# A change to a kernel

A Trainium2 kernel in Tile for eight cores. Each change is traced through the code before it is run; then its result is given, and at the end why.

## The inputs

From the reference program:

~~~python
kernel_name = 'mk_vit_tower_d1_tok_img1024_r4_4554fd'
~~~

The reference program's inputs, by name, type and shape, before any split over the cores:

~~~text
x: bfloat16 [16, 5, 128, 128]
L0_tok_W: bfloat16 [320, 256]
L0_tok_gamma: bfloat16 [256]
L0_attn_Wq: bfloat16 [256, 1024]
L0_attn_Wk: bfloat16 [256, 1024]
L0_attn_Wv: bfloat16 [256, 1024]
L0_attn_Wg: bfloat16 [256, 1024]
L0_attn_Wa: bfloat16 [256, 16]
L0_attn_ba: bfloat16 [16]
L0_attn_Wo: bfloat16 [1024, 256]
L0_attn_gn_w: bfloat16 [1024]
L0_attn_gn_b: bfloat16 [1024]
L0_ffn_w_router: bfloat16 [256, 8]
L0_ffn_w1: bfloat16 [8, 256, 1024]
L0_ffn_b1: bfloat16 [8, 1024]
L0_ffn_w2: bfloat16 [8, 1024, 256]
L0_ffn_b2: bfloat16 [8, 256]
~~~

## The kernel

This version passes the check below.

~~~python
import contextlib
import ml_dtypes
import numpy as np
from concourse import bass, mybir
AF = mybir.ActivationFunctionType
ALU = mybir.AluOpType
BF = mybir.dt.bfloat16
F32 = mybir.dt.float32
C = 112
def input_shard_spec():
    return {"x": (("core_a", "core_b", "hbm"), None, None, None)}
def kernel(tc, ins, outs):
    nc = tc.nc
    full = lambda a: a[tuple(slice(None) for _ in a.shape)]
    ins = {k: full(a) for k, a in ins.items()}
    out = full(outs[0])
    x = ins["x"]
    ii = np.arange(128)
    ident_np = np.eye(128, dtype=np.float32)
    bones_np = np.kron(np.eye(2, dtype=np.float32), np.full((64, 64), 1.0 / 128, np.float32))
    icol_np = (1 + ii[:, None]).astype(np.float32)
    mask_np = np.where(ii[:, None] > ii[None, :], np.float32(-1e30), np.float32(0.0))
    tri_np = (ii[:, None] <= ii[None, :]).astype(np.float32)
    iota_np = np.broadcast_to(1 + ii[None, :], (128, 128)).astype(np.float32)
    cf_d = nc.inline_tensor(np.concatenate([ident_np, bones_np, icol_np, np.kron(np.eye(16), np.ones((8, 1)))], axis=1).astype(np.float32), name="cst_f")
    cb_d = nc.inline_tensor(
        np.concatenate([ident_np, mask_np, mask_np, tri_np, iota_np, np.ones((128, 128), np.float32)], axis=1).astype(ml_dtypes.bfloat16),
        name="cst_b",
    )
    with (
        tc.manual_schedule(engines={mybir.EngineType.PE, mybir.EngineType.Activation, mybir.EngineType.DVE, mybir.EngineType.Pool, mybir.EngineType.SP}),
        tc.sbuf_pool(name="const", bufs=1) as cp,
        tc.sbuf_pool(name="wts", bufs=1) as wp,
        tc.sbuf_pool(name="act", bufs=1) as ap,
        tc.sbuf_pool(name="work", bufs=3) as wk,
        tc.tile_pool(name="dram", bufs=2, space=bass.MemoryType.DRAM) as dp,
        tc.psum_pool(name="psA", bufs=3) as psA,
        tc.psum_pool(name="psC", bufs=1) as psC,
        contextlib.ExitStack() as late,
    ):
        psB_cm = tc.psum_pool(name="psB", bufs=2)
        psB = psB_cm.__enter__()
        pd = {}
        def switch_psum():
            psB_cm.__exit__(None, None, None)
            pd["D"] = late.enter_context(tc.psum_pool(name="psD", bufs=2, reuse_waits="tile"))
        xt = ap.tile([80, 2, 2048], BF, name="xt", tag="th")
        wt = wp.tile([80, 4, 256], BF, name="wt")
        cb = cp.tile([128, 768], BF, name="cb")
        cf = cp.tile([128, 273], F32, name="cf")
        gam = cp.tile([128, 256], BF, name="gam")
        warm = cp.tile([128, 512], BF, name="warm")
        nc.vector.memset(warm[:], 0.0)
        engs = [nc.sync, nc.scalar]
        wsrc = ins["L0_tok_W"].rearrange("(ci j) d -> ci j d", j=8)
        def load_x(b, c, g, eng):
            src = x[b, c].rearrange("(hp i) w -> i hp w", i=8)
            dst = xt[g * 40 + c * 8 : g * 40 + c * 8 + 8, b].rearrange("p (hp w) -> p hp w", w=128)
            eng.dma_start(out=dst[:, :, 0 : 128 - g], in_=src[:, :, g:128])
        nc.gpsimd.dma_start(out=gam[:], in_=ins["L0_tok_gamma"].unsqueeze(0).to_broadcast([128, 256]))
        for g in range(2):
            nc.gpsimd.dma_start(out=wt[g * 40 : g * 40 + 40], in_=wsrc[:, g::2, :])
        for b in range(2):
            for c in range(5):
                for g in range(2):
                    load_x(b, c, g, nc.gpsimd if b == 1 and c == 4 else (nc.sync, nc.scalar)[g])
        nc.scalar.dma_start(out=cb[:], in_=cb_d[:, :])
        wa = wp.tile([128, 2, 32], BF, name="wa")
        nc.vector.memset(wa[:], 0.0)
        nc.sync.dma_start(out=wa[:, :, 0:16], in_=ins["L0_attn_Wa"].rearrange("(k p) n -> p k n", p=128))
        ba_p = cp.tile([1, 32], BF, name="ba_p")
        nc.vector.memset(ba_p[:], 0.0)
        nc.sync.dma_start(out=ba_p[:, 0:16], in_=ins["L0_attn_ba"].unsqueeze(0))
        nc.scalar.dma_start(out=cf[:], in_=cf_d[:, :])
        vec = cp.tile([80, 128], BF, name="vec")
        nc.scalar.dma_start(out=vec[0:64, :], in_=ins["L0_ffn_b1"].rearrange("e (m p) -> (e m) p", p=128))
        nc.scalar.dma_start(out=vec[64:72, :], in_=ins["L0_attn_gn_w"].rearrange("(m p) -> m p", p=128))
        nc.scalar.dma_start(out=vec[72:80, :], in_=ins["L0_attn_gn_b"].rearrange("(m p) -> m p", p=128))
        wr_b = cp.tile([128, 2, 8], BF, name="wr_b")
        nc.scalar.dma_start(out=wr_b[:], in_=ins["L0_ffn_w_router"].rearrange("(k p) n -> p k n", p=128))
        b2_b = cp.tile([8, 256], BF, name="b2_b")
        nc.scalar.dma_start(out=b2_b[:], in_=ins["L0_ffn_b2"][:, :])
        wq = {}
        for nm in ("Wq", "Wk", "Wv", "Wg"):
            wq[nm] = wp.tile([128, 2, 1024], BF, name="w_" + nm)
            nc.sync.dma_start(out=wq[nm][:], in_=ins["L0_attn_" + nm].rearrange("(k p) n -> p k n", p=128))
        wo = wp.tile([128, 8, 256], BF, name="wo")
        w1 = wp.tile([128, 8, 2, 1024], BF, name="w1")
        w2 = wp.tile([128, 8, 8, 256], BF, name="w2")
        def load_late():
            nc.sync.dma_start(out=wo[:], in_=ins["L0_attn_Wo"].rearrange("(m p) n -> p m n", p=128))
            for e in range(8):
                nc.sync.dma_start(out=w1[:, e], in_=ins["L0_ffn_w1"][e].rearrange("(k p) n -> p k n", p=128))
                nc.sync.dma_start(out=w2[:, e], in_=ins["L0_ffn_w2"][e].rearrange("(m p) n -> p m n", p=128))
        identf, bones, icol, hmask = cf[:, 0:128], cf[:, 128:256], cf[:, 256:257], cf[:, 257:273]
        identb, maskb, tri = cb[:, 0:128], cb[:, 128:384].rearrange("p (a c) -> p a c", a=2), cb[:, 384:512]
        iota, onesb = cb[:, 512 : 512 + C], cb[:, 640:768]
        nhalf = cp.tile([128, 8], F32, name="nhalf")
        nc.gpsimd.memset(nhalf[:], -0.5)
        LR = ap.tile([128, 2, 2, 256], BF, name="LR")
        pc6 = ap.tile([64, 8, 2, 256], BF, name="pc6", tag="oT")
        nc.vector.memset(pc6[:, 0:6], 1.0)
        nc.vector.memset(pc6[:, 6:8], 0.0)
        ones = cp.tile([64, 256], F32, name="ones")
        nc.vector.memset(ones[:], 1.0)
        gnw = cp.tile([128, 2, 8], F32, name="gnw")
        b1f = cp.tile([128, 8, 8], F32, name="b1f")
        wrf = cp.tile([128, 2, 8], F32, name="wrf")
        def prep_vec():
            vps = psA.tile([128, 80], BF, name="vps", tag="ps")
            nc.tensor.transpose(vps[:], vec[:], identb[0:80, 0:80])
            nc.vector.tensor_copy(b1f[:].rearrange("p e m -> p (e m)"), vps[:, 0:64])
            nc.vector.tensor_scalar_mul(gnw[:].rearrange("p a m -> p (a m)"), vps[:, 64:80], 0.5)
        h = ap.tile([128, 4, 256], F32, name="h")
        xnT = ap.tile([128, 2, 512], BF, name="xnT")
        qk = ap.tile([128, 8, 2, 512], BF, name="qk")
        v = ap.tile([128, 4, 1024], BF, name="v")
        th = ap.tile([128, 8, 512], BF, name="th")
        oT = ap.tile([128, 8, 512], BF, name="oT", tag="oT")
        D = [ap.tile([128, 16, 384], BF, name=f"D{b}") for b in range(2)]
        def rstd(dst, var):
            nc.gpsimd.tensor_tensor(dst, var, nhalf[:, 0:1], ALU.pow)
        def center_router():
            cps = psA.tile([128, 8], F32, name="cps", tag="ps")
            for k in range(2):
                nc.tensor.matmul(cps[:], onesb, wr_b[:, k, :], start=(k == 0), stop=(k == 1))
            for k in range(2):
                nc.vector.scalar_tensor_tensor(wrf[:, k, :], cps[:], -1.0 / 256, wr_b[:, k, :], ALU.mult, ALU.add)
        def warm_pe(n):
            wps = psC.tile([128, 512], F32, name="wmp", tag="acc")
            for _ in range(n):
                nc.tensor.matmul(wps[:], warm[:, 0:128], warm[:], start=True, stop=True)
        emb = {}
        def embed_mm(b):
            e2_ps = psB.tile([128, 2, 512], F32, name="e_ps", tag="psb")
            for i in range(2):
                for s in range(4):
                    nc.tensor.matmul(e2_ps[:, i, 0:256], xt[:, b, i * 1024 + 2 * s : i * 1024 + 2 * s + 1017 : 8], wt[:, s, :], start=(s == 0), stop=(s == 3))
            emb[b] = e2_ps
        def embed_st(b):
            st = wk.tile([128, 2, 6], F32, name="st", bufs=2)
            for i in range(2):
                nc.vector.bn_stats(st[:, i], emb[b][:, i, 0:256])
            emb[b] = emb[b], st
        def embed_front(b):
            e2_ps, st = emb[b]
            mv = wk.tile([128, 2, 2], F32, name="mv", bufs=2)
            ve = wk.tile([128, 2], F32, name="ve", bufs=2)
            us = []
            for i in range(2):
                nc.vector.bn_aggr(mv[:, i], st[:, i])
            for i in range(2):
                u = wk.tile([128, 256], F32, name="u", tag="u", bufs=4)
                us.append(u)
                nc.vector.scalar_tensor_tensor(u[:], e2_ps[:, i, 0:256], mv[:, i, 0:1], gam[:], ALU.subtract, ALU.mult)
            nc.vector.tensor_scalar_add(ve[:], mv[:, :, 1], 1e-5)
            st2 = wk.tile([128, 2, 6], F32, name="st2", bufs=2)
            mv2 = wk.tile([128, 2, 2], F32, name="mv2", bufs=2)
            w_ = wk.tile([128, 2], F32, name="w_", bufs=2)
            for i in range(2):
                nc.vector.bn_stats(st2[:, i], us[i][:])
            for i in range(2):
                nc.vector.bn_aggr(mv2[:, i], st2[:, i])
            nc.vector.scalar_tensor_tensor(w_[:], ve[:], 1e-5, mv2[:, :, 1], ALU.mult, ALU.add)
            r1 = wk.tile([128, 2], F32, name="r1", bufs=2)
            s2 = wk.tile([128, 2], F32, name="s2", bufs=2)
            nc.gpsimd.tensor_tensor(s2[:], w_[:], nhalf[:, 0:2], ALU.pow)
            nc.gpsimd.tensor_tensor(r1[:], ve[:], nhalf[:, 0:2], ALU.pow)
            emb[b] = us, mv2, s2, r1
        def embed_back(b):
            us, mv2, s2, r1 = emb[b]
            xns = []
            for i in range(2):
                xn = wk.tile([128, 256], BF, name="xn")
                xns.append(xn)
                nc.vector.tensor_scalar(xn[:], us[i][:], mv2[:, i, 0:1], s2[:, i : i + 1], ALU.subtract, ALU.mult)
            x_ps = psA.tile([128, 2, 2, 128], BF, name="x_ps", tag="ps")
            for i in range(2):
                for k in range(2):
                    nc.tensor.transpose(x_ps[:, k, i, :], xns[i][:, k * 128 : k * 128 + 128], identb)
            (nc.scalar.copy if b == 0 else nc.vector.tensor_copy)(xnT[:, :, b * 256 : b * 256 + 256], x_ps[:].rearrange("p k i c -> p k (i c)"))
            for i in range(2):
                nc.gpsimd.tensor_scalar_mul(h[:, 2 * b + i, :], us[i][:], r1[:, i : i + 1])
        def decay_prep():
            a_ps = psA.tile([64, 256], F32, name="a_ps", tag="ps")
            for b in range(2):
                for k in range(2):
                    nc.tensor.matmul(a_ps[32 * b : 32 * b + 32, :], wa[:, k, :], xnT[:, k, b * 256 : b * 256 + 256], start=(k == 0), stop=False)
                nc.tensor.matmul(a_ps[32 * b : 32 * b + 32, :], ba_p[:], cb[0:1, 640:768].unsqueeze(1).to_broadcast([1, 2, 128]), start=False, stop=True)
            sp = wk.tile([64, 256], F32, name="sp", bufs=1)
            nc.scalar.activation(sp[:], a_ps[:], AF.Softplus)
            return sp
        def decay_chain(sp):
            cum = wk.tile([64, 256], F32, name="cum", bufs=1)
            nc.vector.tensor_tensor_scan(cum[:], ones[:], sp[:], 0.0, ALU.mult, ALU.add)
            res = wk.tile([64, 256], F32, name="res", bufs=1)
            nc.vector.tensor_copy(pc6[:, 0, 0], cum[:])
            nc.vector.tensor_tensor(res[:], cum[:], pc6[:, 0, 0], ALU.subtract)
            nc.vector.tensor_copy(pc6[:, 1, 0], res[:])
            nc.vector.tensor_tensor(res[:], res[:], pc6[:, 1, 0], ALU.subtract)
            nc.vector.tensor_copy(pc6[:, 2, 0], res[:])
            nc.vector.tensor_scalar_mul(pc6[:, 3:6, 1], pc6[:, 0:3, 0], -1.0)
            scr = dp.tile([2, 16, 8, 2, 256], BF, name="scr")
            for b in range(2):
                nc.sync.dma_start(out=scr[b], in_=pc6[32 * b : 32 * b + 16])
                nc.sync.dma_start(out=LR[:, b].rearrange("p l x -> p (l x)"), in_=scr[b].rearrange("h k l x -> (h k) (l x)"))
        Lh = {}
        def l_build(b, i, eng):
            Lh[b, i] = wk.tile([128, 2, 256], BF, name="Lh", bufs=8)
            for j in range(2):
                eng.tensor_scalar_mul(Lh[b, i][:, j, :], LR[:, b, 0, :], hmask[:, 2 * i + j : 2 * i + j + 1])
        def qk_mm(b, mp):
            bs = slice(b * 256, b * 256 + 256)
            p = psB.tile([128, 2, 512], F32, name="qk_ps", tag="psb")
            for j in range(2):
                m = 2 * mp + j
                for i, nm in enumerate(("Wq", "Wk")):
                    for k in range(2):
                        nc.tensor.matmul(p[:, j, i * 256 : i * 256 + 256], wq[nm][:, k, m * 128 : m * 128 + 128], xnT[:, k, bs], start=(k == 0), stop=(k == 1))
            nc.scalar.activation(qk[:, 2 * mp : 2 * mp + 2, :, bs], p[:].rearrange("p j (i x) -> p j i x", i=2), AF.Silu)
        def v_mm(t, hf, eng=None):
            p = psA.tile([128, 512], F32, name="v_ps", tag="ps")
            for k in range(2):
                nc.tensor.matmul(p[:], xnT[:, k, t * 128 : t * 128 + 128], wq["Wv"][:, k, hf * 512 : hf * 512 + 512], start=(k == 0), stop=(k == 1))
            (nc.scalar.copy if eng else nc.vector.tensor_copy)(v[:, t, hf * 512 : hf * 512 + 512], p[:])
        def g_mm(b, m):
            bs = slice(b * 256, b * 256 + 256)
            p = psA.tile([128, 512], F32, name="g_ps", tag="ps")
            for k in range(2):
                nc.tensor.matmul(p[:, 0:256], wq["Wg"][:, k, m * 128 : m * 128 + 128], xnT[:, k, bs], start=(k == 0), stop=(k == 1))
            nc.scalar.activation(th[:, m, bs], p[:, 0:256], AF.Tanh, scale=0.5)
            if b == 0:
                nc.gpsimd.tensor_scalar_add(th[:, m, bs], th[:, m, bs], 1.0)
        def d_pair(b, i):
            dps = [psA.tile([128, 512], F32, name="dps", tag="ps") for _ in range(2)]
            for j in range(2):
                dg = dps[j][:].rearrange("p (a c) -> p a c", c=256)[:, :, 0:128]
                Lt, Rt = Lh[b, i][:, j], LR[:, b, 1]
                nc.tensor.matmul(dg, identb, maskb, start=True, stop=False, skip_group_check=True)
                nc.tensor.matmul(dps[j][:, 0:256], Lt[:, 0:128], Rt[:, 0:256], start=False, stop=False, skip_group_check=True)
                nc.tensor.matmul(dps[j][:, 256:384], Lt[:, 128:256], Rt[:, 128:256], start=False, stop=True, skip_group_check=True)
            for j in range(2):
                nc.scalar.activation(D[b][:, 2 * i + j, :], dps[j][:, 0:384], AF.Exp)
        ost = {}
        As, Sp = {}, {}
        def att_s0(b, m):
            bs = slice(b * 256, b * 256 + 256)
            if m == 0:
                ost[b] = wk.tile([128, 8, 6], F32, name="ost", bufs=2)
            if b == 0:
                sps2 = psB.tile([128, 2, 512], F32, name="sps", tag="psb")
                sps = [sps2[:, 0], sps2[:, 1], sps2]
            else:
                sps = [pd["D"].tile([128, 512], F32, name="sps1", tag="pse") for _ in range(2)]
            for hh in range(2):
                ps_ = slice(64 * hh, 64 * hh + 64)
                q_ = qk[ps_, m, 0, bs]
                k_ = qk[ps_, m, 1, bs]
                nc.tensor.matmul(sps[hh][:, 0:256], k_[:, 0:128], q_, start=True, stop=True)
                nc.tensor.matmul(sps[hh][:, 256:384], k_[:, 128:256], q_[:, 128:256], start=True, stop=True)
            As[b, m] = sps
        def att_s(b, m):
            att_s0(b, m)
            att_a(b, m)
        def att_a(b, m, hs=(0, 1)):
            if 0 in hs:
                Sp[b, m] = As[b, m]
                As[b, m] = wk.tile([128, 2, 384], BF, name="A", bufs=4)
            sps, A = Sp[b, m], As[b, m]
            if b == 0:
                nc.vector.tensor_tensor(A[:], sps[2][:, :, 0:384], D[b][:, 2 * m : 2 * m + 2, :], ALU.mult)
            else:
                for hh in hs:
                    nc.vector.tensor_tensor(A[:, hh], sps[hh][:, 0:384], D[b][:, 2 * m + hh, :], ALU.mult)
        def att_o(b, m, st=True):
            bs = slice(b * 256, b * 256 + 256)
            A = As[b, m]
            ops = (psC if b == 0 else psA).tile([128, 512], F32, name="ops", tag="acc" if b == 0 else "ps")
            for hh in range(2):
                hd = 2 * m + hh
                po = slice(64 * hh, 64 * hh + 64)
                nc.tensor.matmul(ops[po, 0:256], v[:, 2 * b, hd * 64 : hd * 64 + 64], A[:, hh, 0:256], start=True, stop=False, skip_group_check=True)
                nc.tensor.matmul(ops[po, 128:256], v[:, 2 * b + 1, hd * 64 : hd * 64 + 64], A[:, hh, 256:384], start=False, stop=True, skip_group_check=True)
            nc.scalar.copy(oT[:, m, bs], ops[:, 0:256])
            if st:
                att_t(b, m)
        def att_t(b, m):
            nc.vector.bn_stats(ost[b][:, m, :], oT[:, m, b * 256 : b * 256 + 256])
        gn_st = {}
        def gn_a(b, g):
            bs = slice(b * 256, b * 256 + 256)
            ms = slice(4 * g, 4 * g + 4)
            o3 = ost[b][:, ms].rearrange("p m (e s) -> p e m s", s=3)
            Y = wk.tile([128, 2, 4, 2], F32, name="Y", bufs=2)
            nc.vector.tensor_copy(Y[:, :, :, 0], o3[:, :, :, 1])
            msq = wk.tile([128, 2, 4], F32, name="msq", bufs=2)
            nc.vector.tensor_tensor(msq[:], o3[:, :, :, 1], o3[:, :, :, 1], ALU.mult)
            nc.vector.scalar_tensor_tensor(Y[:, :, :, 1], o3[:, :, :, 2], 1.0 / 128, msq[:], ALU.mult, ALU.add)
            gn_st[b, g] = Y
        def gn_b(b, g):
            Y = gn_st[b, g]
            gps = psA.tile([128, 4, 2], F32, name="gps", tag="ps")
            for e in range(2):
                nc.tensor.matmul(gps[:].rearrange("p m s -> p (m s)"), bones, Y[:, e].rearrange("p m s -> p (m s)"), start=(e == 0), stop=(e == 1))
            gm = wk.tile([128, 4, 2], F32, name="gm", bufs=2)
            nc.vector.tensor_copy(gm[:], gps[:])
            gv = wk.tile([128, 4], F32, name="gv", bufs=2)
            nc.vector.tensor_tensor(gv[:], gm[:, :, 0], gm[:, :, 0], ALU.mult)
            nc.vector.scalar_tensor_tensor(gv[:], gm[:, :, 1], 1e-5, gv[:], ALU.add, ALU.subtract)
            gr = wk.tile([128, 4], F32, name="gr", bufs=2)
            nc.gpsimd.tensor_tensor(gr[:], gv[:], nhalf[:, 0:4], ALU.pow)
            gn_st[b, g] = gm, gr
        def gn_c(b, g):
            ms = slice(4 * g, 4 * g + 4)
            gm, gr = gn_st[b, g]
            gs = wk.tile([128, 4], F32, name="gs", bufs=2)
            nc.vector.tensor_tensor(gs[:], gr[:], gnw[:, 0, ms], ALU.mult)
            gb = wk.tile([128, 4], F32, name="gb", bufs=2)
            nc.vector.tensor_tensor(gb[:], gm[:, :, 0], gs[:], ALU.mult)
            nc.vector.tensor_tensor(gb[:], gnw[:, 1, ms], gb[:], ALU.subtract)
            gn_st[b, g] = gs, gb
        def gn_m(b, g, i, act=False):
            bs = slice(b * 256, b * 256 + 256)
            gs, gb = gn_st[b, g]
            m = 4 * g + i
            on = wk.tile([128, 256], BF, name="on")
            if act:
                nc.scalar.activation(on[:], oT[:, m, bs], AF.Identity, bias=gb[:, i : i + 1], scale=gs[:, i : i + 1])
            else:
                nc.vector.tensor_scalar(on[:], oT[:, m, bs], gs[:, i : i + 1], gb[:, i : i + 1], ALU.mult, ALU.add)
            ons[b, m] = on
        def gn_g(b, g, i):
            bs = slice(b * 256, b * 256 + 256)
            m = 4 * g + i
            if b == 0:
                nc.vector.tensor_tensor(oT[:, m, bs], th[:, m, bs], ons[b, m][:], ALU.mult)
            else:
                nc.vector.scalar_tensor_tensor(oT[:, m, bs], th[:, m, bs], 1.0, ons[b, m][:], ALU.add, ALU.mult)
        ons = {}
        def gn_ms(b, g, r, acts=()):
            for i in r:
                gn_m(b, g, i, i in acts)
                if i - 1 in r:
                    gn_g(b, g, i - 1)
            gn_g(b, g, r[-1])
        x2 = ap.tile([128, 4, 256], BF, name="x2")
        wgt = ap.tile([128, 4, 8], BF, name="wgt")
        sel = ap.tile([128, 4, 8], BF, name="sel")
        pm = ap.tile([128, 4, 8], F32, name="pm")
        pmb = ap.tile([128, 4, 8], BF, name="pmb")
        rt = {}
        def router_wo(b, g):
            if g == 0:
                rt[b] = pd["D"].tile([128, 2, 256], F32, name="wo_ps", tag="psd" if b == 0 else "pse")
            p = rt[b]
            for m in range(4 * g, 4 * g + 4):
                for i in range(2):
                    t = 2 * b + i
                    nc.tensor.matmul(p[:, i], oT[:, m, t * 128 : t * 128 + 128], wo[:, m, :], start=(m == 0 and i == 0), stop=(m == 7), skip_group_check=True)
        rr = {}
        def r_a(b):
            p = rt[b]
            st = wk.tile([128, 2, 6], F32, name="st", bufs=2)
            xp = psA.tile([128, 2, 2, 128], F32, name="xp", tag="ps")
            for i in range(2):
                t = 2 * b + i
                nc.vector.tensor_tensor(h[:, t, :], p[:, i], h[:, t, :], ALU.add)
            for i in range(2):
                for k in range(2):
                    nc.tensor.transpose(xp[:, i, k, :], h[:, 2 * b + i, k * 128 : k * 128 + 128], identf)
            mv = wk.tile([128, 2, 2], F32, name="mv", bufs=2)
            ve = wk.tile([128, 2], F32, name="ve", bufs=2)
            xT0 = wk.tile([128, 2, 128], F32, name="xT0", bufs=1)
            xT1 = wk.tile([128, 2, 128], F32, name="xT1", bufs=1)
            nc.scalar.copy(xT0[:], xp[:, 0])
            for i in range(2):
                nc.vector.bn_stats(st[:, i], h[:, 2 * b + i, :])
            nc.vector.tensor_copy(xT1[:], xp[:, 1])
            for i in range(2):
                nc.vector.bn_aggr(mv[:, i], st[:, i])
            nc.vector.tensor_scalar_add(ve[:], mv[:, :, 1], 1e-5)
            r1 = wk.tile([128, 2], F32, name="r1", bufs=2)
            nc.gpsimd.tensor_tensor(r1[:], ve[:], nhalf[:, 0:2], ALU.pow)
            rr[b] = mv, r1, (xT0, xT1)
        def r_b(b):
            mv, r1, xTf = rr[b]
            lp = psA.tile([128, 2, 8], F32, name="lp", tag="ps")
            for i in range(2):
                for k in range(2):
                    nc.tensor.matmul(lp[:, i], xTf[i][:, k, :], wrf[:, k, :], start=(k == 0), stop=(k == 1))
            rr[b] = mv, r1, lp
        def r_c(b):
            mv, r1, lp = rr[b]
            ts = slice(2 * b, 2 * b + 2)
            lg = lp
            mx = wk.tile([128, 2, 8], F32, name="mx", bufs=1)
            for i in range(2):
                nc.vector.max(mx[:, i], lg[:, i])
            dd = wk.tile([128, 2, 8], F32, name="dd", bufs=1)
            nc.vector.tensor_tensor(dd[:], lg[:], mx[:, :, 0:1].to_broadcast([128, 2, 8]), ALU.subtract)
            nc.vector.memset(mx[:, :, 2:8], 3e38)
            rep = wk.tile([128, 2, 8], F32, name="rep", bufs=1)
            for i in range(2):
                nc.vector.match_replace(rep[:, i], mx[:, i], lg[:, i], 3.2e38)
            nc.vector.tensor_tensor(sel[:, ts, :], rep[:], lg[:], ALU.not_equal)
            nmr = wk.tile([128, 2], F32, name="nmr", bufs=1)
            nc.vector.scalar_tensor_tensor(nmr[:], mv[:, :, 0], -1.0, r1[:], ALU.mult, ALU.mult)
            nc.scalar.activation(x2[:, 2 * b, :], h[:, 2 * b, :], AF.Identity, bias=nmr[:, 0:1], scale=r1[:, 0:1])
            nc.gpsimd.tensor_scalar(x2[:, 2 * b + 1, :], h[:, 2 * b + 1, :], mv[:, 1, 0:1], r1[:, 1:2], ALU.subtract, ALU.mult)
            nc.vector.tensor_tensor(dd[:], dd[:], r1[:].unsqueeze(2).to_broadcast([128, 2, 8]), ALU.mult)
            tt = wk.tile([128, 2, 8], F32, name="tt", bufs=1)
            nc.scalar.activation(tt[:], dd[:], AF.Tanh, scale=0.5)
            rt[b] = tt
        def r_d(b):
            ts = slice(2 * b, 2 * b + 2)
            pp = psA.tile([128, 2, 8], F32, name="pp", tag="ps")
            nc.tensor.matmul(pp[:, 0], tri, sel[:, 2 * b, :], start=True, stop=True)
            nc.tensor.matmul(pp[:, 1], tri, sel[:, 2 * b + 1, :], start=True, stop=False)
            nc.tensor.matmul(pp[:, 1], onesb, sel[:, 2 * b, :], start=False, stop=True)
            nc.vector.tensor_tensor(pm[:, ts, :], pp[:], sel[:, ts, :], ALU.mult)
            P[b] = ap.tile([128, 2, 8, C], BF, name="P", tag=f"D{b}")
            ex_p(b, 0, nc.vector)
            for e in range(1, 8):
                ex_p(b, e, nc.vector if e == 1 else nc.gpsimd)
            nc.vector.tensor_copy(pmb[:, ts, :], pm[:, ts, :])
        def router_weights(b):
            ts = slice(2 * b, 2 * b + 2)
            tt = rt[b]
            dn = wk.tile([128, 2, 8], F32, name="dn", bufs=1)
            nc.vector.tensor_scalar(dn[:], tt[:], -1.0, 1.0, ALU.mult, ALU.add)
            nc.vector.reciprocal(dn[:], dn[:])
            ex = wk.tile([128, 2, 8], F32, name="ex", bufs=1)
            se = wk.tile([128, 2], F32, name="se", bufs=1)
            nc.vector.scalar_tensor_tensor(ex[:], tt[:], 1.0, dn[:], ALU.add, ALU.mult)
            nc.vector.tensor_reduce(se[:], ex[:], mybir.AxisListType.X, ALU.add)
            nc.vector.reciprocal(se[:], se[:])
            nc.vector.tensor_tensor(ex[:], ex[:], sel[:, ts, :], ALU.mult)
            nc.vector.tensor_tensor(wgt[:, ts, :], ex[:], se[:].unsqueeze(2).to_broadcast([128, 2, 8]), ALU.mult)
        P, PT, acc, wsl = {}, {}, {}, {}
        def dispatch(b):
            acc[b] = psC.tile([128, 512], F32, name="acc", tag="acc")[:].rearrange("p (t d) -> p t d", t=2)
            wps = psA.tile([8, 2, 128], BF, name="wps", tag="ps")
            for tt in range(2):
                nc.tensor.transpose(wps[:, tt], wgt[:, 2 * b + tt, :], identb)
            wT = wk.tile([8, 2, 128], BF, name="wT", bufs=2)
            nc.vector.tensor_copy(wT[:], wps[:])
            for tt in range(2):
                nc.tensor.matmul(acc[b][:, tt], wT[:, tt], b2_b[:], start=(tt == 0), stop=False, skip_group_check=True)
        def ex_p(b, e, eng):
            for tt in range(2):
                t = 2 * b + tt
                eng.tensor_scalar(P[b][:, tt, e, :], iota, pm[:, t, e : e + 1], None, ALU.is_equal)
        xg, hT = {}, {}
        def ex_pt(b, e2):
            pb = psA.tile([C, 2, 256], F32, name="pb", tag="ps")
            for j in range(2):
                for tt in range(2):
                    lw = pmb[:, 2 * b + tt, 2 * e2 + j : 2 * e2 + j + 1].to_broadcast([128, C])
                    nc.tensor.matmul(pb[:, j, tt * 128 : tt * 128 + 128], lw, identb, start=True, stop=True)
            PT[b, e2] = wk.tile([C, 2, 256], BF, name="PT", bufs=2)
            nc.vector.tensor_scalar(PT[b, e2][:], pb[:], icol[0:C], None, ALU.is_equal)
        def ex_gather(b, e, act=False):
            gp = psA.tile([128, 2, C], F32, name="gp", tag="ps")
            for k in range(2):
                for tt in range(2):
                    nc.tensor.matmul(gp[:, k], x2[:, 2 * b + tt, k * 128 : k * 128 + 128], P[b][:, tt, e, :], start=(tt == 0), stop=(tt == 1))
            xg[b, e] = wk.tile([128, 2, C], BF, name="xg")
            (nc.scalar.copy if act else nc.vector.tensor_copy)(xg[b, e][:], gp[:])
        def ex_w1(b, e, hf):
            hp = pd["D"].tile([128, 4, 128], F32, name="hp", tag="psd")
            if hf == 0:
                hT[b, e] = wk.tile([128, 8, C], BF, name="hT")
            for m in range(4):
                for k in range(2):
                    c0 = (4 * hf + m) * 128
                    nc.tensor.matmul(hp[:, m, 0:C], w1[:, e, k, c0 : c0 + 128], xg[b, e][:, k], start=(k == 0), stop=(k == 1))
            for m in range(4):
                nc.scalar.activation(hT[b, e][:, 4 * hf + m, :], hp[:, m, 0:C], AF.Gelu_apprx_tanh, bias=b1f[:, e, 4 * hf + m : 4 * hf + m + 1])
        ys = {}
        def ex_w2(b, e):
            yp = psA.tile([C, 512], F32, name="yp", tag="ps")
            for m in range(8):
                nc.tensor.matmul(yp[:, 0:256], hT[b, e][:, m, :], w2[:, e, m, :], start=(m == 0), stop=(m == 7))
            for tt in range(2):
                nc.tensor.matmul(yp[:, 256:257], P[b][:, tt, e, :], wgt[:, 2 * b + tt, e : e + 1], start=(tt == 0), stop=(tt == 1))
            ys[b, e] = wk.tile([C, 256], BF, name="y")
            nc.vector.tensor_scalar(ys[b, e][:], yp[:, 0:256], yp[:, 256:257], None, ALU.mult)
        def ex_scatter(b, e):
            for tt in range(2):
                nc.tensor.matmul(acc[b][:, tt], PT[b, e // 2][:, e % 2, tt * 128 : tt * 128 + 128], ys[b, e][:], start=False, stop=(e == 7), skip_group_check=True)
        def expert_step(b, i, hook=lambda s: None):
            if i < 8:
                if i < 7 and (b, i) != (0, 0):
                    ex_gather(b, i + 1, b == 0 and i < 4)
                ex_w1(b, i, 0)
                hook(0)
                ex_w1(b, i, 1)
            if i < 8 and i % 2 == 0:
                ex_pt(b, i // 2)
            if i >= 2:
                ex_scatter(b, i - 2)
            hook(1)
            if b == 1 and i == 0:
                router_weights(b)
            if 1 <= i <= 8:
                ex_w2(b, i - 1)
            if b == 1 and i == 1:
                dispatch(b)
            hook(2)
        ov = out.rearrange("b s d -> (b s) d").rearrange("(r t p) d -> p r t d", r=8, p=128)
        def finish(b):
            mine = ap.tile([128, 2, 256], BF, name=f"mine{b}")
            nc.vector.tensor_tensor(mine[:], acc[b], h[:, 2 * b : 2 * b + 2, :], ALU.add)
            every = ap.tile([128, 8, 512], BF, name=f"every{b}", tag="qk" if b == 0 else "v")
            with tc.collective(replica_groups=[list(range(8))], shared_outs=[every[:]], sems=1) as cc:
                (recv,) = cc.sems
                cc.remote_dma_broadcast_einops(every[:], mine[:].rearrange("p t d -> p (t d)"), remote_sem=recv, repeat="R p f -> S p R f")
                cc.wait_inc(recv, 16, acquire=[every[:]])
            ev = every[:].rearrange("p r (t d) -> p r t d", t=2)
            for tt in range(2):
                nc.sync.dma_start(out=ov[:, :, 2 * b + tt], in_=ev[:, :, tt])
        warm_pe(11)
        embed_mm(0)
        embed_st(0)
        warm_pe(5)
        embed_mm(1)
        embed_front(0)
        embed_st(1)
        warm_pe(4)
        embed_back(0)
        embed_front(1)
        warm_pe(2)
        qk_mm(0, 0)
        qk_mm(0, 1)
        embed_back(1)
        sp = decay_prep()
        for hf in range(2):
            v_mm(0, hf)
        qk_mm(0, 2)
        qk_mm(0, 3)
        decay_chain(sp)
        load_late()
        for hf in range(2):
            v_mm(1, hf)
        for m in range(4):
            qk_mm(1, m)
        center_router()
        prep_vec()
        for m in range(2):
            g_mm(0, m)
        for hf in range(2):
            v_mm(2, hf)
        for i in range(4):
            l_build(0, i, nc.vector)
        for i in range(10):
            if i < 8:
                if i in (0, 1):
                    g_mm(0, i + 2)
                d_pair(0, i)
            if i < 4:
                l_build(0, i + 4, nc.vector)
            if 1 <= i < 5:
                l_build(1, i - 1, nc.gpsimd)
            if i == 7:
                gn_b(0, 0)
            if 1 <= i < 9:
                att_s(0, i - 1)
            if i >= 6:
                g_mm(0, i - 2)
            if i == 8:
                d_pair(1, 0)
            if i >= 2:
                att_o(0, i - 2)
            if i == 5:
                gn_a(0, 0)
        switch_psum()
        gn_a(0, 1)
        gn_c(0, 0)
        gn_ms(0, 0, range(0, 2))
        d_pair(1, 1)
        gn_b(0, 1)
        l_build(1, 4, nc.gpsimd)
        l_build(1, 5, nc.gpsimd)
        gn_ms(0, 0, range(2, 4))
        d_pair(1, 2)
        d_pair(1, 3)
        l_build(1, 6, nc.vector)
        router_wo(0, 0)
        gn_c(0, 1)
        gn_ms(0, 1, range(0, 4), (1, 3))
        v_mm(3, 0, 1)
        v_mm(3, 1, 1)
        d_pair(1, 4)
        router_wo(0, 1)
        l_build(1, 7, nc.vector)
        g_mm(1, 0)
        r_a(0)
        d_pair(1, 5)
        r_b(0)
        r_c(0)
        d_pair(1, 6)
        r_d(0)
        att_s0(1, 0)
        d_pair(1, 7)
        att_a(1, 0)
        ex_gather(0, 0, True)
        router_weights(0)
        g_mm(1, 1)
        g_mm(1, 2)
        att_s(1, 1)
        ex_gather(0, 1, True)
        dispatch(0)
        def hook0(i):
            def f(s):
                if s == 0:
                    if i < 4:
                        att_o(1, 2 * i, False)
                    if i < 3:
                        att_s(1, 2 * i + 2)
                        att_t(1, 2 * i)
                    if i == 3:
                        att_t(1, 6)
                        gn_a(1, 0)
                    if i == 4:
                        gn_c(1, 0)
                        gn_ms(1, 0, range(0, 2))
                        gn_b(1, 1)
                        gn_ms(1, 0, range(2, 4))
                    if i == 5:
                        router_wo(1, 1)
                        r_a(1)
                    if i == 6:
                        r_c(1)
                if s == 1:
                    if i < 4:
                        att_o(1, 2 * i + 1, False)
                    if i < 3:
                        att_s(1, 2 * i + 3)
                    if i < 4:
                        att_t(1, 2 * i + 1)
                    if i < 2:
                        g_mm(1, 3 + 2 * i)
                        g_mm(1, 4 + 2 * i)
                    if i == 2:
                        g_mm(1, 7)
                    if i == 3:
                        gn_b(1, 0)
                        gn_a(1, 1)
                    if i == 4:
                        router_wo(1, 0)
                        gn_c(1, 1)
                        gn_ms(1, 1, range(0, 4))
                    if i == 5:
                        r_b(1)
                    if i == 6:
                        r_d(1)
            return f
        for i in range(7):
            expert_step(0, i, hook0(i))
        ex_gather(1, 0)
        expert_step(0, 7)
        expert_step(1, 0)
        expert_step(0, 8)
        expert_step(1, 1, lambda s: (expert_step(0, 9), finish(0)) if s == 1 else None)
        for i in range(2, 10):
            expert_step(1, i)
        finish(1)
~~~

## The check

Each version is built for the chip and then run in the instruction-level simulator with its race detector on. The run must end, and the outputs must be finite and agree with the reference within bounds. A version can fail by a data race, a semaphore race, a deadlock, NaN or inf, wrong values, a read of memory that it has not written, or a refusal by the build. The simulator fills memory that was never written with NaN and refuses most reads of bytes that still belong to an earlier tile. Tile gives a tile its slot at its first write; tiles of one tag take their slots in the order in which the code first writes them, while other ready work may be reordered; a deadlock over slots is found when the kernel is built.

## Change 1, to the kernel above

~~~diff
--- before.py
+++ after.py
@@ -358,13 +358,14 @@
                     t = 2 * b + i
                     nc.tensor.matmul(p[:, i], oT[:, m, t * 128 : t * 128 + 128], wo[:, m, :], start=(m == 0 and i == 0), stop=(m == 7), skip_group_check=True)
         rr = {}
+        def r_a0(b):
+            p = rt[b]
+            for i in range(2):
+                t = 2 * b + i
+                nc.vector.tensor_tensor(h[:, t, :], p[:, i], h[:, t, :], ALU.add)
         def r_a(b):
-            p = rt[b]
             st = wk.tile([128, 2, 6], F32, name="st", bufs=2)
             xp = psA.tile([128, 2, 2, 128], F32, name="xp", tag="ps")
-            for i in range(2):
-                t = 2 * b + i
-                nc.vector.tensor_tensor(h[:, t, :], p[:, i], h[:, t, :], ALU.add)
             for i in range(2):
                 for k in range(2):
                     nc.tensor.transpose(xp[:, i, k, :], h[:, 2 * b + i, k * 128 : k * 128 + 128], identf)
@@ -436,7 +437,7 @@
             nc.vector.reciprocal(se[:], se[:])
             nc.vector.tensor_tensor(ex[:], ex[:], sel[:, ts, :], ALU.mult)
             nc.vector.tensor_tensor(wgt[:, ts, :], ex[:], se[:].unsqueeze(2).to_broadcast([128, 2, 8]), ALU.mult)
-        P, PT, acc, wsl = {}, {}, {}, {}
+        P, PT, acc, wTs = {}, {}, {}, {}
         def dispatch(b):
             acc[b] = psC.tile([128, 512], F32, name="acc", tag="acc")[:].rearrange("p (t d) -> p t d", t=2)
             wps = psA.tile([8, 2, 128], BF, name="wps", tag="ps")
@@ -444,6 +445,9 @@
                 nc.tensor.transpose(wps[:, tt], wgt[:, 2 * b + tt, :], identb)
             wT = wk.tile([8, 2, 128], BF, name="wT", bufs=2)
             nc.vector.tensor_copy(wT[:], wps[:])
+            wTs[b] = wT
+        def dispatch2(b):
+            wT = wTs[b]
             for tt in range(2):
                 nc.tensor.matmul(acc[b][:, tt], wT[:, tt], b2_b[:], start=(tt == 0), stop=False, skip_group_check=True)
         def ex_p(b, e, eng):
@@ -506,6 +510,7 @@
                 ex_w2(b, i - 1)
             if b == 1 and i == 1:
                 dispatch(b)
+                dispatch2(b)
             hook(2)
         ov = out.rearrange("b s d -> (b s) d").rearrange("(r t p) d -> p r t d", r=8, p=128)
         def finish(b):
@@ -576,59 +581,63 @@
         switch_psum()
         gn_a(0, 1)
         gn_c(0, 0)
-        gn_ms(0, 0, range(0, 2))
         d_pair(1, 1)
+        gn_m(0, 0, 0, True)
+        gn_m(0, 0, 1)
         gn_b(0, 1)
         l_build(1, 4, nc.gpsimd)
         l_build(1, 5, nc.gpsimd)
-        gn_ms(0, 0, range(2, 4))
+        gn_m(0, 0, 2, True)
+        gn_m(0, 0, 3)
+        for i in range(4):
+            gn_g(0, 0, i)
         d_pair(1, 2)
         d_pair(1, 3)
         l_build(1, 6, nc.vector)
         router_wo(0, 0)
         gn_c(0, 1)
         gn_ms(0, 1, range(0, 4), (1, 3))
-        v_mm(3, 0, 1)
-        v_mm(3, 1, 1)
         d_pair(1, 4)
         router_wo(0, 1)
         l_build(1, 7, nc.vector)
+        d_pair(1, 5)
+        r_a0(0)
+        d_pair(1, 6)
+        r_a(0)
+        d_pair(1, 7)
+        r_b(0)
         g_mm(1, 0)
-        r_a(0)
-        d_pair(1, 5)
-        r_b(0)
         r_c(0)
-        d_pair(1, 6)
+        g_mm(1, 1)
         r_d(0)
         att_s0(1, 0)
-        d_pair(1, 7)
+        ex_gather(0, 0, True)
         att_a(1, 0)
-        ex_gather(0, 0, True)
+        ex_gather(0, 1, True)
+        att_s(1, 1)
+        g_mm(1, 2)
         router_weights(0)
-        g_mm(1, 1)
-        g_mm(1, 2)
-        att_s(1, 1)
-        ex_gather(0, 1, True)
-        dispatch(0)
         def hook0(i):
             def f(s):
                 if s == 0:
+                    if i == 0:
+                        v_mm(3, 0)
+                        v_mm(3, 1)
                     if i < 4:
                         att_o(1, 2 * i, False)
                     if i < 3:
                         att_s(1, 2 * i + 2)
                         att_t(1, 2 * i)
                     if i == 3:
-                        att_t(1, 6)
-                        gn_a(1, 0)
-                    if i == 4:
                         gn_c(1, 0)
                         gn_ms(1, 0, range(0, 2))
-                        gn_b(1, 1)
-                        gn_ms(1, 0, range(2, 4))
+                    if i == 4:
+                        router_wo(1, 0)
+                        gn_c(1, 1)
+                        gn_ms(1, 1, range(0, 4))
                     if i == 5:
                         router_wo(1, 1)
-                        r_a(1)
+                        r_a0(1)
                     if i == 6:
                         r_c(1)
                 if s == 1:
@@ -636,24 +645,34 @@
                         att_o(1, 2 * i + 1, False)
                     if i < 3:
                         att_s(1, 2 * i + 3)
+                    if i == 3:
+                        gn_ms(1, 0, range(2, 4))
+                        att_t(1, 6)
                     if i < 4:
                         att_t(1, 2 * i + 1)
+                    if i == 0:
+                        dispatch(0)
                     if i < 2:
                         g_mm(1, 3 + 2 * i)
                         g_mm(1, 4 + 2 * i)
                     if i == 2:
                         g_mm(1, 7)
+                        gn_a(1, 0)
                     if i == 3:
+                        gn_a(1, 1)
+                    if i == 5:
+                        r_a(1)
+                    if i == 6:
+                        r_d(1)
+                if s == 2:
+                    if i == 1:
+                        dispatch2(0)
+                    if i == 2:
                         gn_b(1, 0)
-                        gn_a(1, 1)
-                    if i == 4:
-                        router_wo(1, 0)
-                        gn_c(1, 1)
-                        gn_ms(1, 1, range(0, 4))
+                    if i == 3:
+                        gn_b(1, 1)
                     if i == 5:
                         r_b(1)
-                    if i == 6:
-                        r_d(1)
             return f
         for i in range(7):
             expert_step(0, i, hook0(i))
~~~

### Trace

1. The hunks in order.
 (a) `r_a` loses its residual add, which becomes `r_a0(b)`; touches `rt[b]` (pool psD), `h`.
 (b) The unused dict `wsl` becomes `wTs`.
 (c) `dispatch` ends after the copy into `wT` and stores it; `dispatch2` does the two bias matmuls into `acc[b]` (psC, tag `acc`).
 (d) `expert_step` calls both for `b == 1`.
 (e) After `switch_psum()`, the batch-0 group norm is unrolled: `gn_m` for i = 0 to 3, then `gn_g` for i = 0 to 3; tag `on` of pool `work`, `oT`, `th`.
 (f) `v_mm(3, ...)`, `d_pair(1, 5..7)`, `r_a0/r_a/r_b`, `g_mm(1, 0..2)`, the gathers and `router_weights(0)` are reordered; psA tag `ps`, psD tags `psd`/`pse`.
 (g) `hook0` is re-timed, with a new `s == 2` branch; the same tiles for batch 1.

2. Hunk (a). Is `h` complete before `r_a` transposes it? Batch 0: `router_wo(0, 1)`, `d_pair(1, 5)`, `r_a0(0)`, `d_pair(1, 6)`, `r_a(0)`. Batch 1: at i = 5, `router_wo(1, 1)` and `r_a0(1)` at s = 0, `r_a(1)` at s = 1. `rt[b]` is replaced by `tt` only in `r_c`, later both times. The add takes one PSUM input, `p[:, i]`, and one SBUF input, `h`, which respects the limit of one PSUM tensor input that the Trainium skill gives in its PSUM page. Closed.

3. Hunks (b) to (d). `wsl` has no reader. For batch 0, `dispatch(0)` runs at i = 0, s = 1, after `router_weights(0)` wrote `wgt[:, 0:2]`. `dispatch2(0)` runs at i = 1, s = 2. The first scatter is `ex_scatter(0, 0)`, at i = 2. The `start=True` matmul therefore precedes every accumulation in that bank. The earlier user of tag `acc` is `att_o(0, 7)`, whose `nc.scalar.copy` precedes `switch_psum()`. `wT` has 2 slots and two tiles in the whole kernel. Closed by `if i >= 2: ex_scatter(b, i - 2)`.

4. Hunk (e), the tiles. `gn_m` allocates with `on = wk.tile([128, 256], BF, name="on")`, giving no `bufs`. The pool is `tc.sbuf_pool(name="work", bufs=3)`. Tag `on` therefore has three slots. The only reader of each tile is `gn_g`, through `ons[b, m][:]`.
 In the passing kernel `gn_ms` emits `gn_g(b, g, i - 1)` right after `gn_m(b, g, i)`: at most two tiles are unread at any point.

5. The new block by hand, no `on` tile existing before it:
 `gn_m(0, 0, 0, True)`, Activation, tile 0 takes slot 0.
 `gn_m(0, 0, 1)`, Vector, tile 1 takes slot 1.
 `gn_m(0, 0, 2, True)`, Activation, tile 2 takes slot 2.
 `gn_m(0, 0, 3)`, Vector, tile 3 needs a fourth slot. One must be released by its reader.
 The readers are `for i in range(4): gn_g(0, 0, i)`, and all four come after that write. The first, `nc.vector.tensor_tensor(oT[:, m, bs], th[:, m, bs], ons[b, m][:], ALU.mult)`, is also a Vector instruction.

6. Could `gn_g(0, 0, 0)` be moved ahead of `gn_m(0, 0, 3)`? It depends only on tile 0 and `th[:, 0]`, so a free scheduler could choose it as ready work. But the kernel opens `tc.manual_schedule(engines={PE, Activation, DVE, Pool, SP})`, which names the Vector engine; by that name the order of its instructions is the code's order. Then `gn_m(0, 0, 3)` waits for the release of tile 0, and the release waits for `gn_g(0, 0, 0)`, which stands behind `gn_m(0, 0, 3)` on the same engine. The Trainium skill calls the VectorE queue strict FIFO, so nothing on the chip rescues that order either. This is a cycle with one engine in it. The printed lines do not show how `manual_schedule` is implemented; that is the one reservation.

7. Might another slot be free? Tiles 1 and 2 are read only by `gn_g(0, 0, 1)` and `gn_g(0, 0, 2)`, which come later still. Is there another `bufs` for this tag? The diff leaves the `on = wk.tile(...)` line untouched. Might `act=True` bypass the tile? Both arms write `on[:]`. Count: four tiles, three slots, no reader in between. The suspicion stands.

8. Hunk (f), the rest. `lp` from `r_b(0)` is live across `g_mm(1, 0)` until `r_c(0)`: two of three psA slots. `d_pair` takes two and its Exp calls release both. `d_pair(1, 7)` reads `Lh[1, 7]`, built by `l_build(1, 7, nc.vector)` earlier. `att_s0(1, 0)` takes both `pse` slots, `att_a(1, 0)` reads them, and only then `att_s(1, 1)` allocates. `att_a(1, 0)` reads `D[1]` heads 0 and 1, from `d_pair(1, 0)`. `ex_gather(0, 0)` and `(0, 1)` follow `r_c(0)` and `r_d(0)`, which write `x2` and `P[0]`. Closed.
 `v_mm(3, 0)` and `v_mm(3, 1)` at i = 0, s = 0 stand before `att_o(1, 0)`, the first reader of `v[:, 3]`. Closed.

9. Hunk (g). `att_t(1, 0..3)` runs at i = 0 and 1; `gn_a(1, 0)` at i = 2, s = 1; `gn_b(1, 0)` at i = 2, s = 2; `gn_c(1, 0)` at i = 3, s = 0. `att_t(1, 4)` and `(1, 5)` run at i = 2, `(1, 6)` and `(1, 7)` at i = 3, s = 1, before `gn_a(1, 1)` in the same branch; `gn_b(1, 1)` at s = 2; `gn_c(1, 1)` at i = 4.
 `th` for batch 1: m = 0 to 2 before the loop, 3 and 4 at i = 0, 5 and 6 at i = 1, 7 at i = 2; first use is at i = 3. `router_wo(1, 0)` at i = 4 follows all four gates of group 0, and `router_wo(1, 1)` at i = 5 those of group 1. `r_b(1)` at i = 5, s = 2 precedes `r_c(1)` at i = 6. `gn_ms` here keeps its interleaving, so tag `on` is not exceeded. Closed.

10. Weighing. Data flow, PSUM tiles and the batch-1 timing hold. The one fault is in hunk (e): four `on` tiles are written before any is read, in three slots, with the blocked write and the releasing read both on the Vector engine in code order. It does not depend on timing, and it comes before any output. The forecast is a deadlock over slots, found when the kernel is built; the reservation is that the builder might move the read forward.

Verdict before the run: it deadlocks (chance of passing: 8 in 100).

### Result

The version deadlocked.

~~~text
concourse.bass_interp.DeadlockException: Deadlock detected!
Tile on_809 (needed by I-810, InstTensorScalarPtr from kernel.py::330) is waiting for a slot of tag 'on' (without tag= or offset=, a tile's tag is its name) of pool 'work' (bufs=3); all of that tag's slots are held by on_787, on_789, on_807.
If the tiles on a line above must be live at the same time, raise bufs= for their tag or give some of them another tag.
Core 0, ins I-811, InstTensorTensor from kernel.py::336 deadlocked waiting for instruction I-810, InstTensorScalarPtr from kernel.py::330 to start in instruction I-811
Core 0, ins I-812, InstTensorTensor from kernel.py::336 deadlocked waiting for instruction I-811, InstTensorTensor from kernel.py::336 to start in instruction I-812
Core 0, ins I-813, InstTensorTensor from kernel.py::336 deadlocked waiting for instruction I-812, InstTensorTensor from kernel.py::336 to start in instruction I-813
Core 0, ins I-814, InstTensorTensor from kernel.py::336 deadlocked waiting for instruction I-810, InstTensorScalarPtr from kernel.py::330 to complete in instruction I-814
Core 0, ins I-836, InstTensorScalarPtr from kernel.py::211 deadlocked waiting for instruction I-814, InstTensorTensor from kernel.py::336 to start in instruction I-836
Core 0, ins I-837, InstTensorScalarPtr from kernel.py::211 deadlocked waiting for instruction I-836, InstTensorScalarPtr from kernel.py::211 to start in instruction I-837
Core 0, ins I-839, InstMatmult from kernel.py::359 deadlocked waiting for instruction I-811, InstTensorTensor from kernel.py::336 to complete in instruction I-839
Core 0, ins I-840, InstMatmult from kernel.py::359 deadlocked waiting for instruction I-811, InstTensorTensor from kernel.py::336 to complete in instruction I-840
Core 0, ins I-840, InstMatmult from kernel.py::359 
~~~

## Trying a fix

Step 5 found this: on_809, needed by I-810, is tile 3, and on_787, on_789, on_807 are tiles 0 to 2, filling bufs=3; I-811 is likely the stuck gn_g(0, 0, 0). Reading tile 0 before tile 3's write needs no further SBUF, unlike a fourth buffer.

~~~diff
--- before.py
+++ after.py
@@ -589,6 +589,7 @@
         l_build(1, 5, nc.gpsimd)
         gn_m(0, 0, 2, True)
+        gn_g(0, 0, 0)
         gn_m(0, 0, 3)
-        for i in range(4):
+        for i in range(1, 4):
             gn_g(0, 0, i)
         d_pair(1, 2)
~~~

The first gate now stands before the fourth write, so slot 0 is released and at most three on tiles are live. It waits only for the Activation write of tile 0 and for th[:, 0], both issued earlier, so no cycle forms. The gate writes oT block 0, while gn_m(0, 0, 3) reads block 3. No space is added. The remaining risk is a second fault in the reordered PSUM schedule or the batch-1 hooks, which a recount leaves clean. Chance of passing: 90 in 100.

The patched version passed the check.

The run confirms that the patched version builds, ends and agrees with the reference (in the simulator, not on a chip). The patch cures the fault: a slot is released before the fourth write. It gives up a small part of the change, since one gate no longer follows all four `gn_m` calls. Raising `bufs` for `on` is untested here. The other hunks passed together; none was tested alone.

## Why change 1 failed

The deciding rule is that a tile takes its slot at its first write, and a full tag yields a slot only once a holder's last access, here its reader, is done. The check's text gives the first half, and the message shows the write waiting for a slot while three tiles hold all of them. Under `tc.manual_schedule(...)`, which lists DVE, Vector instructions keep their code order, so the first gate, itself a Vector instruction, must stand before the blocked Vector write. Before the change, `gn_ms` protected these lines: it emitted `gn_g(b, g, i - 1)` right after `gn_m(b, g, i)`.

On a chip. The build stops while the instructions are being ordered, so no program exists and nothing reaches a chip.

The trace in hindsight. The forecast was right, with the right cause. Steps 4 and 5 decided it, and step 6 added that the blocked write and the releasing read share the Vector engine.

Step 6 rested on the name `manual_schedule`, whose implementation is not printed. The first result settles that doubt: I-811 waits for I-810 to start, so the builder did not move the read forward. The closures of steps 2, 3, 8 and 9 were not run in the failing version, because the build stopped. The patched version keeps those hunks and passed, so no second fault showed behind the first.

To carry over. When a change unrolls a write-then-read loop over tiles of one tag into all writes followed by all reads, count the tiles written before the first read against that tag's `bufs`. Under manual scheduling, check whether the releasing read stands behind the blocked write on the same engine, or waits for it through another engine.
